# A change to a kernel

A Trainium2 kernel in Tile for eight cores. Each change is traced through the code before it is run; then its result is given, and at the end why.

## The inputs

From the reference program:

~~~python
kernel_name = 'mk_adaln_d1_jaxref_r2_3463e7'
~~~

The reference program's inputs, by name, type and shape, before any split over the cores:

~~~text
L0_attn_x: bfloat16 [4, 2048, 512]
L0_attn_Wq: bfloat16 [512, 512]
L0_attn_bq: bfloat16 [512]
L0_attn_Wk: bfloat16 [512, 512]
L0_attn_bk: bfloat16 [512]
L0_attn_Wv: bfloat16 [512, 512]
L0_attn_bv: bfloat16 [512]
L0_attn_Wo: bfloat16 [512, 512]
L0_attn_bo: bfloat16 [512]
L0_ffn_Wg: bfloat16 [512, 16]
L0_ffn_bg: bfloat16 [16]
L0_ffn_W1: bfloat16 [16, 512, 2048]
L0_ffn_b1: bfloat16 [16, 2048]
L0_ffn_W2: bfloat16 [16, 2048, 512]
L0_ffn_b2: bfloat16 [16, 512]
L0_c: bfloat16 [4, 512]
L0_wmod: bfloat16 [512, 3072]
~~~

## The kernel

This version passes the check below.

~~~python
import concourse.bass as bass
from concourse import mybir
from concourse.bass import IndirectOffsetOnAxis
BF = mybir.dt.bfloat16
F32 = mybir.dt.float32
I32 = mybir.dt.int32
I16 = mybir.dt.int16
U32 = mybir.dt.uint32
ALU = mybir.AluOpType
ACTF = mybir.ActivationFunctionType
AX = mybir.AxisListType
GROUPS = [list(range(8))]
ROW = 259
SCALE = 1.0 / 32 ** 0.5
EPS = 1e-5
ALL = ("core_a", "core_b", "hbm")
def input_shard_spec():
    return {
        "L0_wmod": (None, ALL),
        "L0_attn_Wq": (None, "hbm"),
        "L0_attn_Wk": (None, ("core_a", "core_b")),
        "L0_attn_Wv": (None, "hbm"),
        "L0_attn_Wo": (("core_a", "core_b"), None),
        "L0_ffn_W1": (ALL, None, None),
        "L0_ffn_b1": (ALL, None),
        "L0_ffn_W2": (ALL, None, None),
        "L0_ffn_b2": (ALL, None),
    }
def kernel(tc, ins, outs):
    nc = tc.nc
    V, S, G, T, SY = nc.vector, nc.scalar, nc.gpsimd, nc.tensor, nc.sync
    x4 = ins["L0_attn_x"]
    xflat = x4.rearrange("b l d -> (b l) d")
    out = outs[0].rearrange("b l d -> (b l) d")
    pid = nc.partition_id()
    xg = nc.dram_tensor("xg", [8192, ROW], I32)
    def after(later, earlier, why):
        tc.add_manual_dep(
            later.ins, earlier.ins.name,
            mybir.DependencyInfo(mybir.DependencyClass.Sync, mybir.DependencyReason.DATA), reason=why)
    with (
        tc.sbuf_pool(name="const", bufs=1) as cp,
        tc.sbuf_pool(name="wts", bufs=1) as wp,
        tc.psum_pool(name="ps", bufs=1) as ps,
    ):
        att = tc.sbuf_pool(name="att", bufs=2)
        kp = att.__enter__()
        S.preload_act_table_set("natural_log_exp_and_others")
        def early(shape, dt, name):
            return kp.tile(shape, dt, name=name, bufs=1)
        def tp_ps(shape, dt=BF):
            return ps.tile(shape, dt, name="tp", tag="tp", bufs=2)
        def mm_ps(shape, dt=F32):
            return ps.tile(shape, dt, name="mm", tag="mm", bufs=3)
        def sm_ps(shape, dt=F32):
            return ps.tile(shape, dt, name="sm", tag="sm", bufs=2)
        def load(eng, shape, name, src, dt=BF, pool=None):
            t = early(shape, dt, name) if pool is None else pool.tile(shape, dt, name=name)
            eng.dma_start(out=t[:], in_=src)
            return t
        def cols_of(name):
            return ins[name].rearrange("(t p) d -> p t d", p=128)
        c_sb = load(SY, [4, 512], "c_sb", ins["L0_c"][:, :])
        Wkq = load(S, [128, 4, 128], "Wkq", cols_of("L0_attn_Wk"))
        Wqh = load(S, [128, 4, 256], "Wqh", cols_of("L0_attn_Wq"))
        vr = early([40, 128], BF, "vr")
        SY.dma_start(out=vr[32:36, :], in_=ins["L0_attn_bq"].rearrange("(t p) -> t p", p=128))
        SY.dma_start(out=vr[36:40, :], in_=ins["L0_attn_bv"].rearrange("(t p) -> t p", p=128))
        SY.dma_start(out=vr[0:32, :], in_=ins["L0_ffn_b1"].rearrange("e (t p) -> (e t) p", p=128))
        wm = load(S, [128, 4, 384], "wm", cols_of("L0_wmod"))
        xt = early([128, 8, 512], BF, "xt")
        xv = xflat.rearrange("(j k p) d -> p j k d", k=8, p=128)
        def load_x(lo, hi, dep=None):
            d = SY.dma_start(out=xt[:, lo:hi, :], in_=xv[:, lo:hi, bass.ds(pid, 1), :])
            if dep is not None:
                after(d, dep, "later segments come behind the modulation")
        Woo = load(SY, [128, 512], "Woo", ins["L0_attn_Wo"][:, :])
        load_x(0, 2)
        Wvh = load(SY, [128, 4, 256], "Wvh", cols_of("L0_attn_Wv"))
        S_sb = load(SY, [64, 512], "S_sb", x4.rearrange("b (n s) d -> (b n) s d", s=128)[:, 0, :])
        bo1 = early([1, 512], BF, "bo1")
        Wg = cp.tile([128, 4, 16], BF, name="Wg")
        bg4 = early([4, 16], BF, "bg4")
        b2r = cp.tile([1, 2, 512], BF, name="b2r")
        def late_loads(dep):
            load_x(4, 8, dep)
            SY.dma_start(out=bo1[:], in_=ins["L0_attn_bo"].rearrange("(o d) -> o d", o=1))
            SY.dma_start(out=Wg[:], in_=ins["L0_ffn_Wg"].rearrange("(t p) e -> p t e", p=128))
            SY.dma_start(out=bg4[:], in_=ins["L0_ffn_bg"].rearrange("(o d) -> o d", o=1).to_broadcast([4, 16]))
            SY.dma_start(out=b2r[:], in_=ins["L0_ffn_b2"].rearrange("(o e) d -> o e d", o=1))
        W1s = [wp.tile([128, 4, 2048], BF, name="W1_%d" % e, bufs=1) for e in range(2)]
        W2s = [wp.tile([128, 16, 512], BF, name="W2_%d" % e, bufs=1) for e in range(2)]
        def load_w1(e, dep):
            for t in range(4):
                d = SY.dma_start(out=W1s[e][:, t, :], in_=ins["L0_ffn_W1"][e, t * 128:(t + 1) * 128, :])
                after(d, dep, "weights come behind the attention's loads")
        def load_w2(e, dep):
            for t in range(4):
                d = SY.dma_start(
                    out=W2s[e][:, t * 4:(t + 1) * 4, :],
                    in_=ins["L0_ffn_W2"][e, t * 512:(t + 1) * 512, :].rearrange("(t p) d -> p t d", p=128))
                after(d, dep, "weights come behind the attention's loads")
        def band(t, pat, lo, width, cm):
            G.affine_select(out=t, in_=t, pattern=pat, compare_op=ALU.is_ge, fill=0.0, base=lo, channel_multiplier=cm)
            G.affine_select(out=t, in_=t, pattern=[[-st, n] for st, n in pat], compare_op=ALU.is_ge, fill=0.0,
                            base=width - 1 - lo, channel_multiplier=-cm)
        ident = cp.tile([128, 128], BF, name="ident")
        with tc.high_priority():
            for one in (ident,):
                G.memset(one[:], 1.0)
                G.affine_select(out=one[:], in_=one[:], pattern=[[-1, 128]], compare_op=ALU.is_equal,
                                fill=0.0, base=0, channel_multiplier=1)
        warm = cp.tile([128, 512], BF, name="warm")
        V.memset(warm[:], 0.0)
        aside = ps.tile([128, 512], F32, name="aside", tag="ix", bufs=1)
        wps, ips = aside[:, 0:448], aside[0:32, 448:512]
        for i in range(6):
            T.matmul(wps, lhsT=warm[:, 0:128], rhs=warm[:, 0:448], start=True, stop=True)
        triu = cp.tile([128, 128], BF, name="triu")
        G.memset(triu[:], 1.0)
        G.affine_select(out=triu[:], in_=triu[:], pattern=[[1, 128]], compare_op=ALU.is_gt,
                        fill=0.0, base=0, channel_multiplier=-1)
        triun = cp.tile([128, 128], BF, name="triun")
        G.tensor_scalar(triun[:], triu[:], -1.0, None, op0=ALU.mult)
        nones = cp.tile([128, 128], BF, name="nones")
        G.memset(nones[:], -1.0)
        iorep = cp.tile([128, 2, 32, 16], I16, name="iorep")
        ones = cp.tile([128, 128], BF, name="ones")
        G.memset(ones[:], 1.0)
        epsb = cp.tile([128, 1], F32, name="epsb")
        G.memset(epsb[:], EPS)
        zer = cp.tile([128, 64], F32, name="zer")
        G.memset(zer[:], 0.0)
        iota_i = cp.tile([128, 128], I32, name="iota_i")
        G.iota(iota_i[:], pattern=[[1, 128]], base=0, channel_multiplier=0)
        selT = cp.tile([4, 4, 128], BF, name="selT")
        G.tensor_copy(selT[:], ident[0:4, 0:4].unsqueeze(2).to_broadcast([4, 4, 128]))
        bsel = cp.tile([4, 64], BF, name="bsel")
        G.memset(bsel[:], 1.0)
        band(bsel[:], [[1, 64]], 0, 16, -16)
        moff = cp.tile([4, 64], BF, name="moff")
        G.tensor_scalar(moff[:], bsel[:], -1.0, 1e30, op0=ALU.add, op1=ALU.mult)
        pid2 = cp.tile([128, 2], I32, name="pid2")
        V.tensor_copy(pid2[:], iota_i[:, bass.ds(pid * 2, 2)])
        own = cp.tile([64, 8, 1], BF, name="own")
        V.tensor_copy(own[:], ident[0:64, 0:64].rearrange("p (j k) -> p j k", k=8)[:, :, bass.ds(pid, 1)])
        selh = cp.tile([64, 8, 128], BF, name="selh")
        prow_i = cp.tile([128, 1], I32, name="prow_i")
        G.iota(prow_i[:], pattern=[[0, 1]], base=1, channel_multiplier=1)
        prow = cp.tile([128, 1], F32, name="prow")
        G.tensor_copy(prow[:], prow_i[:])
        G.tensor_copy(iorep[:, 0], iota_i[:, 0:32].unsqueeze(2).to_broadcast([128, 32, 16]))
        G.tensor_scalar(iorep[:, 1], iorep[:, 0], 32.0, None, op0=ALU.mult)
        blkf = cp.tile([128, 64], BF, name="blkf")
        G.tensor_copy(blkf[:], iota_i[:, 0:64])
        shift = cp.tile([32, 4, 128], BF, name="shift")
        G.memset(shift[:], 1.0)
        G.affine_select(out=shift[:], in_=shift[:], pattern=[[-32, 4], [1, 128]], compare_op=ALU.is_equal,
                        fill=0.0, base=0, channel_multiplier=-1)
        shift128 = cp.tile([32, 4, 128], BF, name="shift128")
        G.tensor_scalar(shift128[:], shift[:], 128.0, None, op0=ALU.mult)
        ET = mybir.EngineType
        order = tc.manual_schedule(engines={ET.PE, ET.DVE, ET.Activation, ET.Pool})
        order.__enter__()
        def rstd_of(dst, var, n, P=128):
            lnv = kp.tile([P, n], F32, name="lnv%d" % n, bufs=4)
            S.activation(lnv[:], var, ACTF.Ln, bias=epsb[0:P, :])
            S.activation(dst, lnv[:], ACTF.Exp, scale=-0.5)
        Mb = early([128, 8, 257], BF, "Mb")
        Nb = early([128, 8, 257], BF, "Nb")
        Mloc = early([128, 257], BF, "Mloc")
        Nloc = early([128, 257], BF, "Nloc")
        mod = early([128, 8, 12], F32, "mod")
        mymod = early([128, 3, 4], F32, "mymod")
        cc0 = tc.collective(replica_groups=GROUPS, shared_outs=[mod[:], Mb[:], Nb[:]], sems=3)
        cc = cc0.__enter__()
        modv = mod[:].rearrange("p r (k b) -> p (r k) b", b=4)
        nv = Nb[:].rearrange("p (c h) f -> p c h f", h=2)
        def ncols(it):
            return nv[:, :, it // 2, (it % 2) * 128:(it % 2) * 128 + 128]
        def mcol(i):
            return modv[:, 4 * i:4 * i + 4, :]
        cps0 = sm_ps([128, 4, 4], BF)
        for t in range(4):
            T.transpose(cps0[:, t, :], c_sb[:, t * 128:(t + 1) * 128], ident[0:4, 0:4])
        es = early([128, 4, 4], F32, "es")
        S.activation(es[:], cps0[:], ACTF.Exp, scale=-1.0)
        V.tensor_scalar(es[:], es[:], 1.0, None, op0=ALU.add)
        V.reciprocal(es[:], es[:])
        sT = early([128, 4, 4], F32, "sT")
        V.tensor_tensor(sT[:], es[:], cps0[:], op=ALU.mult)
        s2 = early([128, 4, 2, 4], BF, "s2")
        V.tensor_copy(s2[:, :, 0, :], sT[:])
        V.tensor_tensor(s2[:, :, 1, :], sT[:], s2[:, :, 0, :], op=ALU.subtract)
        vps = tp_ps([128, 40])
        T.transpose(vps[:], vr[:], ident[0:40, 0:40])
        vcol = cp.tile([128, 40], F32, name="vcol")
        S.copy(vcol[:], vps[:])
        b8 = cp.tile([128, 8], BF, name="b8")
        V.tensor_copy(b8[:], vcol[:, 32:40])
        def keep_warm(n):
            for _ in range(n):
                T.matmul(wps, lhsT=warm[:, 0:128], rhs=warm[:, 0:448], start=True, stop=True)
        def product(dst, left, right, bias, loc, sem):
            p = mm_ps([128, 257])
            for it in range(2):
                for et in range(4):
                    T.matmul(p[:, it * 128:(it + 1) * 128], lhsT=left[:, et, it * 128:(it + 1) * 128], rhs=right[:, et, :],
                             start=et == 0, stop=et == 3)
            for et in range(4):
                T.matmul(p[:, 256:257], lhsT=right[:, et, :], rhs=b8[:, bias + et:bias + et + 1], start=et == 0, stop=et == 3)
            S.copy(loc[:], p[:])
            return cc.remote_dma_broadcast_einops(dst[:], loc[:], remote_sem=sem, repeat="R p f -> S p R f")
        inc_m = product(Mb, Wqh, Wkq, 0, Mloc, cc.sems[1])
        mps = sm_ps([128, 3, 2, 4])
        for k in range(3):
            for t in range(4):
                T.matmul(mps[:, k, :, :].rearrange("p s b -> p (s b)"), lhsT=wm[:, t, k * 128:(k + 1) * 128],
                         rhs=s2[:, t, :, :].rearrange("p s b -> p (s b)"), start=t == 0, stop=t == 3)
        load_x(2, 4, V.tensor_reduce(mymod[:], mps[:].rearrange("p k s b -> p k b s"), axis=AX.X, op=ALU.add))
        inc_mod = cc.remote_dma_broadcast_einops(
            mod[:], mymod[:].rearrange("p k b -> p (k b)"), remote_sem=cc.sems[0], repeat="R p f -> S p R f")
        wop = tp_ps([128, 4, 128])
        for et in range(4):
            T.transpose(wop[:, et, :], Woo[:, et * 128:(et + 1) * 128], ident[:])
        WoTo = early([128, 4, 128], BF, "WoTo")
        mvs = early([128, 8, 2], F32, "mvs")
        rs1 = early([128, 8], F32, "rs1")
        xhs = {}
        hT = early([128, 4, 8, 128], BF, "hT")
        def ln1_stats(j):
            st = kp.tile([128, 6], F32, name="st", bufs=4)
            V.bn_stats(st[:], xt[:, j, :])
            V.bn_aggr(mvs[:, j, :], st[:])
        def ln1_xh(j, eng):
            xhs[j] = kp.tile([128, 512], BF, name="xh", bufs=6)
            eng.tensor_scalar(xhs[j][:], xt[:, j, :], mvs[:, j, 0:1], rs1[:, j:j + 1], op0=ALU.subtract, op1=ALU.mult)
        def ln1_t(j):
            p = tp_ps([128, 4, 128])
            for t in range(4):
                T.transpose(p[:, t, :], xhs[j][:, t * 128:(t + 1) * 128], ident[:])
            return p
        def ln1_part(j, eng, p, ts):
            b = j // 2
            for t in ts:
                sc, bi = ca1[:, t, b:b + 1], modv[:, t, b:b + 1]
                if eng is S:
                    S.activation(hT[:, t, j, :], p[:, t, :], ACTF.Identity, bias=bi, scale=sc)
                else:
                    V.tensor_scalar(hT[:, t, j, :], p[:, t, :], sc, bi, op0=ALU.mult, op1=ALU.add)
        ca1 = cp.tile([128, 4, 4], F32, name="ca1")
        cb1 = cp.tile([128, 4, 4], F32, name="cb1")
        cbT = cp.tile([128, 4, 4], BF, name="cbT")
        sbT = cp.tile([128, 4, 4], BF, name="sbT")
        gT = cp.tile([128, 2, 4, 4], BF, name="gT")
        gab = early([4, 512], BF, "gab")
        def pair_rstd(j):
            rstd_of(rs1[:, j:j + 2], mvs[:, j:j + 2, 1], 2)
        V.tensor_copy(WoTo[:], wop[:])
        ln1_stats(0)
        ln1_stats(1)
        inc_n = product(Nb, Wvh, WoTo, 4, Nloc, cc.sems[2])
        pair_rstd(0)
        stS = kp.tile([64, 6], F32, name="stS")
        V.bn_stats(stS[:], S_sb[:])
        mvS = kp.tile([64, 2], F32, name="mvS")
        V.bn_aggr(mvS[:], stS[:])
        rsS = kp.tile([64, 1], F32, name="rsS")
        rstd_of(rsS[:], mvS[:, 1:2], 1, 64)
        ln1_xh(0, V)
        ln1_xh(1, V)
        V.tensor_scalar(S_sb[:], S_sb[:], mvS[:, 0:1], rsS[:], op0=ALU.subtract, op1=ALU.mult)
        t0, t1 = ln1_t(0), ln1_t(1)
        G.tensor_copy(selh[:], own[:].to_broadcast([64, 8, 128]))
        pS = sm_ps([128, 4, 64], BF)
        for t in range(4):
            T.transpose(pS[:, t, :], S_sb[:, t * 128:(t + 1) * 128], ident[0:64, 0:64])
        cc.wait_inc(cc.sems[0], inc_mod, acquire=[mod[:]])
        V.tensor_scalar(ca1[:], mcol(1), 1.0, None, op0=ALU.add)
        ln1_part(0, V, t0, range(4))
        ln1_part(1, S, t1, range(4))
        keep_warm(4)
        cc.wait_inc(cc.sems[1], inc_m, acquire=[Mb[:]])
        kb = cp.tile([128, 4], F32, name="kb")
        got_m = V.tensor_scalar(kb[:], Mb[:].rearrange("p (c h) f -> p c h f", h=2)[:, :, 0, 256], SCALE, None, op0=ALU.mult)
        late_loads(got_m)
        load_w1(0, got_m)
        load_w2(0, got_m)
        load_w1(1, got_m)
        hST = early([128, 4, 64], BF, "hST")
        hSf = early([128, 4, 4, 16], F32, "hSf")
        V.tensor_tensor(hSf[:], pS[:].rearrange("p t (b n) -> p t b n", b=4),
                        ca1[:].unsqueeze(3).to_broadcast([128, 4, 4, 16]), op=ALU.mult)
        V.tensor_tensor(hST[:].rearrange("p t (b n) -> p t b n", b=4), hSf[:],
                        mcol(0).unsqueeze(3).to_broadcast([128, 4, 4, 16]), op=ALU.add)
        g2 = modv.rearrange("p (w z) b -> p w z b", w=2)[:, :, 8:12, :]
        gm = early([128, 2, 4, 4], F32, "gm")
        gs = early([128, 2, 4, 4], F32, "gs")
        V.scalar_tensor_tensor(gm[:], g2, -1.0, g2, op0=ALU.mult, op1=ALU.max)
        V.tensor_scalar(gs[:], g2, 0.0, -0.5, op0=ALU.is_ge, op1=ALU.add)
        V.tensor_scalar(gm[:], gm[:], 0.25, 2.0, op0=ALU.max, op1=ALU.mult)
        V.tensor_tensor(gT[:], gm[:], gs[:], op=ALU.mult)
        WgB = cp.tile([128, 4, 4, 16], BF, name="WgB")
        G.tensor_scalar(cb1[:], mcol(4), 1.0, None, op0=ALU.add)
        G.tensor_copy(sbT[:], mcol(3))
        G.tensor_copy(cbT[:], cb1[:])
        for b in range(4):
            G.tensor_tensor(WgB[:, b, :, :], Wg[:], cb1[:, :, b:b + 1].to_broadcast([128, 4, 16]), op=ALU.mult)
        qTs = {}
        def mblock(it, jt):
            return Mb[:, 2 * jt + it // 2, (it % 2) * 128:(it % 2) * 128 + 128]
        def q_half(p, b, half, k):
            if half == 0 and k == 0:
                qTs[b] = kp.tile([128, 4, 256], BF, name="qT", bufs=3)
            jt = 2 * half + k
            for it in range(4):
                T.matmul(p[:, k, :], lhsT=mblock(it, jt),
                         rhs=hT[:, it, 2 * b:2 * b + 2, :].rearrange("p a s -> p (a s)"), start=it == 0, stop=it == 3)
        def q_out(p, b, half):
            for k in range(2):
                jt = 2 * half + k
                S.activation(qTs[b][:, jt, :], p[:, k, :], ACTF.Identity, bias=kb[:, jt:jt + 1], scale=SCALE)
        def make_q(b, half):
            p = mm_ps([128, 2, 256])
            q_half(p, b, half, 0)
            q_half(p, b, half, 1)
            q_out(p, b, half)
        def softmax_a(sc, P, n, tag):
            nb = kp.tile([P, 1], F32, name="nb" + tag)
            V.tensor_reduce(nb[:], sc, axis=AX.X, op=ALU.max, negate=True)
            sm = kp.tile([P, 1], F32, name="smm" + tag)
            ex = kp.tile([P, n], F32, name="ex" + tag)
            S.activation(ex[:], sc, ACTF.Exp, bias=nb[:], accum_out=sm[:])
            return ex, sm
        def softmax_b(dst, ex, sm):
            V.reciprocal(sm[:], sm[:])
            V.tensor_scalar(dst, ex[:], sm[:], None, op0=ALU.mult)
        live = [dict() for _ in range(8)]
        def scores(a):
            d = live[a]
            ba, s = divmod(a, 2)
            sc = sm_ps([128, 128])
            for it in range(4):
                T.matmul(sc[:], lhsT=qTs[ba][:, it, s * 128:(s + 1) * 128], rhs=hT[:, it, a, :], start=it == 0, stop=it == 3)
            d["ex"], d["sm"] = softmax_a(sc[:], 128, 128, "a")
        make_q(0, 0)
        make_q(0, 1)
        ln1_stats(2)
        ln1_stats(3)
        pair_rstd(2)
        qsp = sm_ps([128, 4, 64])
        for jt in range(4):
            for it in range(4):
                T.matmul(qsp[:, jt, :], lhsT=mblock(it, jt), rhs=hST[:, it, :], start=it == 0, stop=it == 3)
        qS = early([128, 4, 64], BF, "qS")
        V.scalar_tensor_tensor(qS[:], qsp[:], SCALE, kb[:].unsqueeze(2).to_broadcast([128, 4, 64]), op0=ALU.mult, op1=ALU.add)
        gap = tp_ps([4, 512])
        for t in range(4):
            T.transpose(gap[:, t * 128:(t + 1) * 128], gT[:, 0, t, :], ident[:])
        scores(0)
        ln1_xh(2, V)
        ln1_xh(3, V)
        S.copy(gab[:], gap[:])
        gps = sm_ps([64, 64])
        for it in range(4):
            T.matmul(gps[:], lhsT=qS[:, it, :], rhs=hST[:, it, :], start=it == 0, stop=False)
        T.matmul(gps[:], lhsT=bsel[:], rhs=moff[:], start=False, stop=True)
        ag = early([64, 64], BF, "ag")
        exg, smg = softmax_a(gps[:], 64, 64, "g")
        t2 = ln1_t(2)
        gbcs = []
        def late_stats(e):
            ln1_stats(e)
            rstd_of(rs1[:, e:e + 1], mvs[:, e, 1:2], 1)
        def gate_rows(b):
            p = mm_ps([128, 512])
            T.matmul(p[:], lhsT=selT[:, b, :], rhs=gab[:], start=True, stop=True)
            gbc = early([128, 512], BF, "gbc%d" % b)
            if b == 0:
                V.tensor_copy(gbc[:], p[:])
            else:
                S.copy(gbc[:], p[:])
            gbcs.append(gbc)
        cc.wait_inc(cc.sems[2], inc_n, acquire=[Nb[:]])
        cc0.__exit__(None, None, None)
        vsp = mm_ps([64, 512])
        for it in range(4):
            T.matmul(vsp[:], lhsT=hST[:, it, :], rhs=ncols(it), start=it == 0, stop=it == 3)
        late_stats(4)
        keep_warm(1)
        softmax_b(ag[:], exg, smg)
        vS = early([64, 512], BF, "vS")
        S.copy(vS[:], vsp[:])
        nbp = sm_ps([1, 512], BF)
        for c in range(4):
            T.transpose(nbp[:, c * 128:(c + 1) * 128], Nb[:, 2 * c, 256:257], ident[:])
        rrow = early([1, 512], BF, "rrow")
        agp = sm_ps([64, 64], BF)
        T.transpose(agp[:], ag[:], ident[0:64, 0:64])
        at0 = kp.tile([128, 128], BF, name="at")
        softmax_b(at0[:], live[0]["ex"], live[0]["sm"])
        agT = early([64, 64], BF, "agT")
        V.tensor_copy(agT[:], agp[:])
        V.scalar_tensor_tensor(rrow[:], nbp[:], 2.0, bo1[:], op0=ALU.mult, op1=ALU.add)
        p = sm_ps([128, 128], BF)
        T.transpose(p[:], at0[:], ident[:])
        atT0 = kp.tile([128, 128], BF, name="atT")
        S.copy(atT0[:], p[:])
        keep_warm(1)
        t3 = ln1_t(3)
        ln1_part(3, S, t3, range(4))
        g8 = mm_ps([64, 512])
        T.matmul(g8[:], lhsT=bsel[:], rhs=gab[:], start=True, stop=True)
        ga8 = early([64, 512], BF, "ga8")
        S.copy(ga8[:], g8[:])
        gate_rows(0)
        ln1_part(2, S, t2, range(4))
        R = early([64, 512], BF, "R")
        def head_rows():
            rp8 = mm_ps([64, 512])
            T.matmul(rp8[:], lhsT=ones[0:1, 0:64], rhs=rrow[:], start=True, stop=False)
            T.matmul(rp8[:], lhsT=agT[:], rhs=vS[:], start=False, stop=True)
            V.tensor_tensor(R[:], rp8[:], ga8[:], op=ALU.mult)
        tab = cp.tile([4, 3, 512], BF, name="tab")
        def table_row(k):
            src = (cbT[:], sbT[:], gT[:, 1])[k]
            p = tp_ps([4, 512])
            for t in range(4):
                T.transpose(p[:, t * 128:(t + 1) * 128], src[:, t, :], ident[:])
            S.copy(tab[:, k, :], p[:])
        lhi = cp.tile([4, 16], BF, name="lhi")
        llo = cp.tile([4, 16], BF, name="llo")
        def gate_bias():
            lps = sm_ps([4, 16])
            for it in range(4):
                T.matmul(lps[:], lhsT=sbT[:, it, :], rhs=Wg[:, it, :], start=it == 0, stop=it == 3)
            lrow = cp.tile([4, 16], F32, name="lrow")
            V.tensor_tensor(lrow[:], lps[:], bg4[:], op=ALU.add)
            V.tensor_copy(lhi[:], lrow[:])
            V.tensor_tensor(llo[:], lrow[:], lhi[:], op=ALU.subtract)
        xr = cp.tile([128, 8, ROW], I32, name="xr")
        Ejs = [cp.tile([128, 8], U32, name="E%d" % j) for j in range(8)]
        mk = cp.tile([128, 2, 64], BF, name="mk")
        cum = cp.tile([128, 2, 65], BF, name="cum")
        G.memset(cum[:, 0, 0:1], -4.0)
        G.memset(cum[:, 1, 0:1], 4.0)
        G.memset(cum[0:1, 1, 0:1], 5.0)
        metas = [xr[:, j, 256:259].bitcast(F32) for j in range(8)]
        x1s = [xr[:, j, 0:256].bitcast(BF) for j in range(8)]
        def attend(a, atT, v):
            op = mm_ps([128, 512])
            T.matmul(op[:], lhsT=ident[:], rhs=xt[:, a, :], start=True, stop=False)
            T.matmul(op[:], lhsT=selh[:, a, :], rhs=R[:], start=False, stop=False)
            T.matmul(op[:], lhsT=atT[:], rhs=v[:], start=False, stop=True)
            return op
        def values(a):
            vp = mm_ps([128, 512])
            for it in range(4):
                T.matmul(vp[:], lhsT=hT[:, it, a, :], rhs=ncols(it), start=it == 0, stop=it == 3)
            return vp
        def gated(a, vp):
            v = kp.tile([128, 512], BF, name="v")
            V.tensor_tensor(v[:], vp[:], gbcs[a // 2][:], op=ALU.mult)
            return v
        def first_tick():
            head_rows()
            vp = values(0)
            ln1_xh(4, V)
            v = gated(0, vp)
            scores(1)
            late_stats(5)
            op = attend(0, atT0, v)
            S.copy(x1s[0], op[:])
            te = ln1_t(4)
            ln1_part(4, V, te, (2, 3))
            normal(1)
            ln1_part(4, S, te, (0, 1))
            make_q(1, 0)
        def normal(a):
            live[a]["at"] = kp.tile([128, 128], BF, name="at")
            softmax_b(live[a]["at"][:], live[a]["ex"], live[a]["sm"])
        def tick(t):
            a, ba = t, t // 2
            d = live[a]
            b = t - 1 if t >= 1 else None
            c = t - 2 if t >= 2 else None
            e = t + 4 if t < 4 else None
            if t > 1:
                normal(t)
            at = d["at"]
            if e is not None:
                ln1_xh(e, V)
            if c is not None:
                second_t(c)
            if t < 6:
                qp = mm_ps([128, 2, 256])
                q_half(qp, t // 2 + 1, t % 2, 0)
                q_half(qp, t // 2 + 1, t % 2, 1)
            p = tp_ps([128, 128])
            T.transpose(p[:], at[:], ident[:])
            atT = kp.tile([128, 128], BF, name="atT")
            S.copy(atT[:], p[:])
            if t < 6:
                q_out(qp, t // 2 + 1, t % 2)
            if b is not None:
                second_stats(b)
            if t in (5, 7):
                route_pos(t - 5, 2)
                route_keys(t - 5, 2)
                route_first(t - 5, 2)
            if t == 6:
                route_second(0, 2)
            if 0 < t < 3:
                late_stats(t + 5)
            vp = values(a)
            if e is not None:
                te = ln1_t(e)
                ln1_part(e, S, te, (0, 1))
            v = gated(a, vp)
            if b is not None:
                second_norm(b)
            if c is not None:
                logits(c)
            if t < 7:
                scores(a + 1)
            op = attend(a, atT, v)
            if c is not None:
                choose(c)
            S.copy(x1s[a], op[:])
            if e is not None:
                ln1_part(e, V, te, (2, 3))
            if t == 1:
                gate_bias()
            if c is not None:
                V.reciprocal(metas[c][:, 2:3], live[c]["sm2"][:])
                send_rows(c)
            if t in (1, 3, 5):
                gate_rows((t + 1) // 2)
            if t == 4:
                route_mask(0, 2)
            if t == 6:
                route_mask(2, 2)
                slot_sums(0, 2)
            if t == 7:
                route_second(2, 2)
            if t >= 5:
                arrive(t - 5)
                bases(2, None)
        def second_t(c):
            xh2T = kp.tile([128, 4, 128], BF, name="xh2T")
            p = tp_ps([128, 4, 128])
            for q in range(4):
                T.transpose(p[:, q, :], live[c]["xh2"][:, q * 128:(q + 1) * 128], ident[:])
            S.copy(xh2T[:], p[:])
            live[c]["xh2T"] = xh2T
        def second_stats(b):
            st = kp.tile([128, 6], F32, name="st", bufs=4)
            V.bn_stats(st[:], x1s[b])
            V.bn_aggr(metas[b][:, 0:2], st[:])
            rstd_of(metas[b][:, 1:2], metas[b][:, 1:2], 1)
        def logits(c):
            lp = sm_ps([128, 16])
            for q in range(4):
                T.matmul(lp[:], lhsT=live[c]["xh2T"][:, q, :], rhs=WgB[:, c // 2, q, :], start=q == 0, stop=False)
            T.matmul(lp[:], lhsT=selT[:, c // 2, :], rhs=lhi[:], start=False, stop=False)
            T.matmul(lp[:], lhsT=selT[:, c // 2, :], rhs=llo[:], start=False, stop=True)
            live[c]["lp"] = lp
        def choose(c):
            lp = live[c]["lp"]
            m8 = kp.tile([128, 8], F32, name="m8")
            i8 = kp.tile([128, 8], U32, name="i8", bufs=3)
            V.max_with_indices(m8[:], i8[:], lp[:])
            nm = kp.tile([128, 1], F32, name="nm")
            V.tensor_scalar(nm[:], m8[:, 0:1], -1.0, None, op0=ALU.mult)
            ex2 = kp.tile([128, 16], F32, name="ex2")
            sm2 = kp.tile([128, 1], F32, name="sm2")
            S.activation(ex2[:], lp[:], ACTF.Exp, bias=nm[:], accum_out=sm2[:])
            live[c]["sm2"] = sm2
            live[c]["inc"] = cc.remote_dma_broadcast_einops(
                Ejs[c][:], i8[:, 0:1], remote_sem=cc.sems[c], repeat="R p f -> S p (R f)")
        def tail():
            second_t(6)
            second_stats(7)
            logits(6)
            choose(6)
            slot_sums(2, 2)
            second_norm(7)
            V.reciprocal(metas[6][:, 2:3], live[6]["sm2"][:])
            second_t(7)
            route_mask(4, 2)
            route_pos(4, 2)
            logits(7)
            route_keys(4, 2)
            choose(7)
            send_rows(6)
            route_first(4, 2)
            V.reciprocal(metas[7][:, 2:3], live[7]["sm2"][:])
            send_rows(7)
            table_row(0)
            route_second(4, 2, True)
            table_row(1)
            slot_sums(4, 2)
            arrive(3)
            bases(1, live[4]["seen"])
            route_mask(6, 2)
            table_row(2)
            route_pos(6, 2)
            route_keys(6, 2)
            route_first(6, 2)
            route_second(6, 2, True)
            slot_sums(6, 2)
            for j in range(4, 8):
                arrive(j)
            bases(2, live[6]["seen"])
        def second_norm(b):
            live[b]["xh2"] = kp.tile([128, 512], BF, name="xh2", bufs=3)
            V.tensor_scalar(live[b]["xh2"][:], x1s[b], metas[b][:, 0:1], metas[b][:, 1:2], op0=ALU.subtract, op1=ALU.mult)
        def send_rows(c):
            live[c]["incx"] = cc.remote_dma_broadcast_einops(
                xg[c * 1024:(c + 1) * 1024, :], xr[:, c, :], remote_sem=cc.sems[8 + c], repeat="R p f -> S (R p) f")
        def route_mask(j, n):
            w, bl = 8 * n, slice(8 * j, 8 * (j + n))
            for k in range(n):
                cc.wait_inc(cc.sems[j + k], live[j + k]["inc"], acquire=[Ejs[j + k][:]])
                live[j]["seen"] = V.tensor_tensor(
                    mk[:, :, 8 * (j + k):8 * (j + k + 1)], Ejs[j + k][:].unsqueeze(1).to_broadcast([128, 2, 8]),
                    pid2[:].unsqueeze(2).to_broadcast([128, 2, 8]), op=ALU.is_equal)
            for e in range(2):
                V.tensor_tensor_scan(cum[:, e, 8 * j + 1:8 * j + w + 1], mk[:, e, bl], zer[:, 0:w],
                                     cum[:, e, 8 * j:8 * j + 1], op0=ALU.add, op1=ALU.add)
        def route_pos(j, n):
            w, bl = 8 * n, slice(8 * j, 8 * (j + n))
            rp = sm_ps([128, 2, w])
            for e, (tri, one) in enumerate(((triun, nones), (triu, ones))):
                T.matmul(rp[:, e, :], lhsT=tri[:], rhs=mk[:, e, bl], start=True, stop=False)
                T.matmul(rp[:, e, :], lhsT=one[:], rhs=cum[:, e, bl], start=False, stop=True)
            live[j]["pos"] = rp
        def route_keys(j, n):
            w, bl = 8 * n, slice(8 * j, 8 * (j + n))
            ks = kp.tile([128, 2, w], F32, name="ks", bufs=1)
            V.tensor_tensor(ks[:], live[j]["pos"][:], mk[:, :, bl], op=ALU.mult)
            ki = kp.tile([128, w], I16, name="ki", bufs=1)
            V.scalar_tensor_tensor(ki[:], ks[:, 0, :], -1.0, ks[:, 1, :], op0=ALU.add, op1=ALU.add)
            hi = kp.tile([128, w], I16, name="hi", bufs=1)
            V.tensor_scalar(hi[:], ki[:], -32, None, op0=ALU.bitwise_and)
            lo = kp.tile([128, w], I16, name="lo", bufs=1)
            V.tensor_scalar(lo[:], ki[:], 31, None, op0=ALU.bitwise_and)
            live[j]["hl"] = hi, lo
        def route_first(j, n):
            w = 8 * n
            hi, lo = live[j]["hl"]
            oh = kp.tile([128, 32, w], BF, name="oh", bufs=1)
            V.tensor_tensor(oh[:], hi[:].unsqueeze(1).to_broadcast([128, 32, w]), iorep[:, 1, :, 0:w], op=ALU.is_equal)
            A = kp.tile([128, 32, w], BF, name="A", bufs=1)
            V.tensor_tensor(A[:], lo[:].unsqueeze(1).to_broadcast([128, 32, w]), iorep[:, 0, :, 0:w], op=ALU.is_equal)
            live[j]["A"], live[j]["oh"] = A, oh
        def route_second(j, n, aside=False):
            w, bl = 8 * n, slice(8 * j, 8 * (j + n))
            oh = live[j]["oh"]
            Bm = kp.tile([128, 64, w], BF, name="Bm", bufs=1)
            V.tensor_tensor(Bm[:, 32:64, :], oh[:], blkf[:, bl].unsqueeze(1).to_broadcast([128, 32, w]), op=ALU.mult)
            if aside:
                S.activation(Bm[:, 0:32, :], oh[:], ACTF.Copy, scale=prow[:])
            else:
                V.tensor_scalar(Bm[:, 0:32, :], oh[:], prow[:], None, op0=ALU.mult)
            live[j]["B"] = Bm
        def slot_sums(j, n):
            A, Bm = live[j]["A"], live[j]["B"]
            for i in range(8 * n):
                T.matmul(ips, lhsT=A[:, :, i], rhs=Bm[:, :, i], start=j + i == 0, stop=j + n == 8 and i == 8 * n - 1)
        def arrive(j):
            xgj = xg[j * 1024:(j + 1) * 1024, :]
            cc.wait_inc(cc.sems[8 + j], live[j]["incx"], acquire=[xgj])
        pieces = iter(range(32))
        def bases(n, behind):
            for _, c in zip(range(n), pieces):
                base(c, behind)
        def base(c, behind):
            rows = slice(c * 256, (c + 1) * 256)
            d = SY.dma_start(out=out[rows, :], in_=xg[rows, 0:256].bitcast(BF), cond=(pid == 0))
            if behind is not None:
                after(d, behind, "base rows come behind the exchange")
        with tc.collective(replica_groups=GROUPS, shared_outs=[xg[:, :]] + [e[:] for e in Ejs], sems=16) as cc:
            first_tick()
            for t in range(1, 8):
                tick(t)
            tail()
        b2bc = []
        for e in range(2):
            p = sm_ps([128, 512])
            T.matmul(p[:], lhsT=ones[0:1, :], rhs=b2r[:, e, :], start=True, stop=True)
            row = cp.tile([128, 512], BF, name="b2bc%d" % e)
            S.copy(row[:], p[:])
            b2bc.append(row)
        slb = cp.tile([32, 2, 8, 4], BF, name="slb")
        V.tensor_copy(slb[:], ips.rearrange("p (v q h) -> p v q h", v=2, h=4))
        ip2 = sm_ps([128, 8])
        for h in range(4):
            T.matmul(ip2[:], lhsT=shift[:, h, :], rhs=slb[:, 0, :, h], start=h == 0, stop=False)
        for h in range(4):
            T.matmul(ip2[:], lhsT=shift128[:, h, :], rhs=slb[:, 1, :, h], start=False, stop=h == 3)
        bad = cp.tile([128, 8], F32, name="bad")
        V.tensor_scalar(bad[:], ip2[:], 0.5, 16384.0, op0=ALU.is_lt, op1=ALU.mult)
        idx = cp.tile([128, 8], I32, name="idx")
        V.scalar_tensor_tensor(idx[:], ip2[:], -1.0, bad[:], op0=ALU.add, op1=ALU.add)
        att.__exit__(None, None, None)
        late = tc.sbuf_pool(name="late", bufs=2, reuse_waits="tile")
        kp = late.__enter__()
        keep_warm(3)
        gts = []
        for q in range(8):
            gt = kp.tile([128, ROW], I32, name="gt%d" % q, bufs=1)
            after(G.memset(gt[:], 0), live[6]["seen"], "gathers' tiles come behind the routing's sends")
            gts.append(gt)
        for q in range(8):
            gath = G.indirect_dma_start(out=gts[q][:], out_offset=None, in_=xg[:, :],
                                        in_offset=IndirectOffsetOnAxis(ap=idx[:, q:q + 1], axis=0),
                                        bounds_check=8191, oob_is_err=False)
            bases(1, gath)
        bases(32, gath)
        load_w2(1, gath)
        bti = cp.tile([128, 8], I32, name="bti")
        V.tensor_scalar(bti[:], idx[:], 11, None, op0=ALU.arith_shift_right)
        ohb = cp.tile([128, 8, 4], BF, name="ohb")
        V.tensor_tensor(ohb[:], bti[:].unsqueeze(2).to_broadcast([128, 8, 4]),
                        iota_i[:, 0:4].unsqueeze(1).to_broadcast([128, 8, 4]), op=ALU.is_equal)
        obT = cp.tile([4, 8, 128], BF, name="obT")
        def batch_rows(lo, hi):
            obp = tp_ps([4, 8, 128])
            for q in range(lo, hi):
                T.transpose(obp[:, q, :], ohb[:, q, :], ident[:])
            V.tensor_copy(obT[:, lo:hi, :], obp[:, lo:hi, :])
        batch_rows(0, 1)
        idall = kp.tile([128, 8, 8], I32, name="idall", bufs=1)
        yas = [kp.tile([128, 8, 512], BF, name="ya%d" % q, bufs=1) for q in range(8)]
        metaq = [gt[:, 256:259].bitcast(F32) for gt in gts]
        xqs = [gt[:, 0:256].bitcast(BF) for gt in gts]
        blocks = [dict() for _ in range(8)]
        def selected(q, k, p):
            T.matmul(p[:], lhsT=obT[:, q, :], rhs=tab[:, k, :], start=True, stop=True)
            return p
        def modulated(q):
            pc = selected(q, 0, sm_ps([128, 512]))
            pb = selected(q, 1, sm_ps([128, 512]))
            cbt = kp.tile([128, 512], BF, name="cbt")
            S.copy(cbt[:], pc[:])
            sbt = kp.tile([128, 512], BF, name="sbt")
            S.copy(sbt[:], pb[:])
            xq = kp.tile([128, 512], BF, name="xq")
            V.tensor_scalar(xq[:], xqs[q], metaq[q][:, 0:1], metaq[q][:, 1:2], op0=ALU.subtract, op1=ALU.mult)
            h1 = kp.tile([128, 512], BF, name="h1")
            V.tensor_tensor(h1[:], xq[:], cbt[:], op=ALU.mult)
            blocks[q]["h2"] = kp.tile([128, 512], BF, name="h2")
            V.tensor_tensor(blocks[q]["h2"][:], h1[:], sbt[:], op=ALU.add)
        def turned(q):
            p = tp_ps([128, 4, 128])
            for t in range(4):
                T.transpose(p[:, t, :], blocks[q]["h2"][:, t * 128:(t + 1) * 128], ident[:])
            blocks[q]["hT"] = kp.tile([128, 4, 128], BF, name="hT", bufs=3)
            S.copy(blocks[q]["hT"][:], p[:])
        def gains(q):
            pg = selected(q, 2, sm_ps([128, 512]))
            gbt = kp.tile([128, 512], F32, name="gbt", bufs=2)
            S.activation(gbt[:], pg[:], ACTF.Copy, scale=metaq[q][:, 2:3])
            z = kp.tile([128, 512], F32, name="z", bufs=2)
            V.tensor_tensor(z[:], gbt[:], b2bc[q // 4][:], op=ALU.mult)
            V.tensor_tensor(z[:], z[:], xqs[q], op=ALU.add)
            blocks[q]["gbt"], blocks[q]["z"] = gbt, z
        def hidden(q, hg):
            e = q // 4
            p = mm_ps([128, 4, 128])
            for h in range(4):
                ht = hg * 4 + h
                for t in range(4):
                    T.matmul(p[:, h, :], lhsT=W1s[e][:, t, ht * 128:(ht + 1) * 128], rhs=blocks[q]["hT"][:, t, :],
                             start=t == 0, stop=t == 3)
            for h in range(4):
                ht = hg * 4 + h
                bcol = vcol[:, e * 16 + ht:e * 16 + ht + 1]
                if hg % 2:
                    S.activation(blocks[q]["aT"][:, ht, :], p[:, h, :], ACTF.Relu, bias=bcol)
                else:
                    V.tensor_scalar(blocks[q]["aT"][:, ht, :], p[:, h, :], bcol, 0.0, op0=ALU.add, op1=ALU.max)
        incs = []
        def rows_out(q, lo, hi):
            if lo == 0 and hi > 0:
                cc.wait_inc(cc.sems[q], incs[q], acquire=[yas[q][:]] + ([idall[:]] if q == 0 else []))
            for r in range(lo, hi):
                sc_i = G.indirect_dma_start(out=out[:, :], out_offset=IndirectOffsetOnAxis(ap=idall[:, r, q:q + 1], axis=0),
                                            in_=yas[q][:, r, :], in_offset=None, bounds_check=8191, oob_is_err=False)
                tc.declare_no_dep(sc_i.ins, group="sc", reason="rows of distinct tokens")
                tc.add_to_no_dep_group("sc", sc_i.ins)
        with tc.collective(replica_groups=GROUPS, shared_outs=[idall[:]] + [y[:] for y in yas], sems=8) as cc:
            modulated(0)
            batch_rows(1, 8)
            keep_warm(4)
            turned(0)
            keep_warm(2)
            for q in range(8):
                blocks[q]["aT"] = kp.tile([128, 16, 128], BF, name="aT")
                hidden(q, 0)
                hidden(q, 1)
                if q < 7:
                    modulated(q + 1)
                hidden(q, 2)
                hidden(q, 3)
                gains(q)
                if q < 7:
                    turned(q + 1)
                p = mm_ps([128, 512])
                for ht in range(16):
                    T.matmul(p[:], lhsT=blocks[q]["aT"][:, ht, :], rhs=W2s[q // 4][:, ht, :], start=ht == 0, stop=ht == 15)
                y1 = kp.tile([128, 512], F32, name="y1")
                V.tensor_tensor(y1[:], p[:], blocks[q]["gbt"][:], op=ALU.mult)
                y2 = kp.tile([128, 512], BF, name="y2")
                V.tensor_tensor(y2[:], y1[:], blocks[q]["z"][:], op=ALU.add)
                split = {0: 0, 1: 0, 2: 1, 3: 3}.get(q, 4)
                if q >= 1:
                    rows_out(q - 1, 0, split)
                inc = 0
                if q == 0:
                    inc += cc.remote_dma_broadcast_einops(idall[:], idx[:], remote_sem=cc.sems[0], repeat="R p f -> S p R f")
                inc += cc.remote_dma_broadcast_einops(yas[q][:], y2[:], remote_sem=cc.sems[q], repeat="R p f -> S p R f")
                incs.append(inc)
                if q >= 1:
                    rows_out(q - 1, split, 8)
            rows_out(7, 0, 8)
            order.__exit__(None, None, None)
        late.__exit__(None, None, None)
~~~

## The check

Each version is built for the chip and then run in the instruction-level simulator with its race detector on. The run must end, and the outputs must be finite and agree with the reference within bounds. A version can fail by a data race, a semaphore race, a deadlock, NaN or inf, wrong values, a read of memory that it has not written, or a refusal by the build. The simulator fills memory that was never written with NaN and refuses most reads of bytes that still belong to an earlier tile. Tile gives a tile its slot at its first write; tiles of one tag take their slots in the order in which the code first writes them, while other ready work may be reordered; a deadlock over slots is found when the kernel is built.

## Change 1, to the kernel above

~~~diff
--- before.py
+++ after.py
@@ -157,6 +157,8 @@
         G.memset(shift[:], 1.0)
         G.affine_select(out=shift[:], in_=shift[:], pattern=[[-32, 4], [1, 128]], compare_op=ALU.is_equal,
                         fill=0.0, base=0, channel_multiplier=-1)
+        ohb = cp.tile([128, 8, 96], BF, name="ohb")
+        G.memset(ohb[:], 0.0)
         shift128 = cp.tile([32, 4, 128], BF, name="shift128")
         G.tensor_scalar(shift128[:], shift[:], 128.0, None, op0=ALU.mult)
         ET = mybir.EngineType
@@ -421,13 +423,13 @@
             T.matmul(rp8[:], lhsT=ones[0:1, 0:64], rhs=rrow[:], start=True, stop=False)
             T.matmul(rp8[:], lhsT=agT[:], rhs=vS[:], start=False, stop=True)
             V.tensor_tensor(R[:], rp8[:], ga8[:], op=ALU.mult)
-        tab = cp.tile([4, 3, 512], BF, name="tab")
+        tab = cp.tile([96, 512], BF, name="tab")
         def table_row(k):
             src = (cbT[:], sbT[:], gT[:, 1])[k]
             p = tp_ps([4, 512])
             for t in range(4):
                 T.transpose(p[:, t * 128:(t + 1) * 128], src[:, t, :], ident[:])
-            S.copy(tab[:, k, :], p[:])
+            S.copy(tab[32 * k:32 * k + 4, :], p[:])
         lhi = cp.tile([4, 16], BF, name="lhi")
         llo = cp.tile([4, 16], BF, name="llo")
         def gate_bias():
@@ -721,12 +723,12 @@
         load_w2(1, gath)
         bti = cp.tile([128, 8], I32, name="bti")
         V.tensor_scalar(bti[:], idx[:], 11, None, op0=ALU.arith_shift_right)
-        ohb = cp.tile([128, 8, 4], BF, name="ohb")
-        V.tensor_tensor(ohb[:], bti[:].unsqueeze(2).to_broadcast([128, 8, 4]),
-                        iota_i[:, 0:4].unsqueeze(1).to_broadcast([128, 8, 4]), op=ALU.is_equal)
-        obT = cp.tile([4, 8, 128], BF, name="obT")
+        V.tensor_tensor(ohb[:].rearrange("p q (g c) -> p q g c", g=3)[:, :, :, 0:4],
+                        bti[:].unsqueeze(2).unsqueeze(3).to_broadcast([128, 8, 3, 4]),
+                        iota_i[:, 0:4].unsqueeze(1).unsqueeze(1).to_broadcast([128, 8, 3, 4]), op=ALU.is_equal)
+        obT = cp.tile([96, 8, 128], BF, name="obT")
         def batch_rows(lo, hi):
-            obp = tp_ps([4, 8, 128])
+            obp = tp_ps([96, 8, 128])
             for q in range(lo, hi):
                 T.transpose(obp[:, q, :], ohb[:, q, :], ident[:])
             V.tensor_copy(obT[:, lo:hi, :], obp[:, lo:hi, :])
@@ -737,35 +739,36 @@
         xqs = [gt[:, 0:256].bitcast(BF) for gt in gts]
         blocks = [dict() for _ in range(8)]
         def selected(q, k, p):
-            T.matmul(p[:], lhsT=obT[:, q, :], rhs=tab[:, k, :], start=True, stop=True)
+            T.matmul(p[:], lhsT=obT[32 * k:32 * k + 4, q, :], rhs=tab[32 * k:32 * k + 4, :], start=True, stop=True)
             return p
         def modulated(q):
             pc = selected(q, 0, sm_ps([128, 512]))
             pb = selected(q, 1, sm_ps([128, 512]))
+            pg = selected(q, 2, ps.tile([128, 512], F32, name="pg", tag="ix", bufs=1) if q else mm_ps([128, 512]))
             cbt = kp.tile([128, 512], BF, name="cbt")
             S.copy(cbt[:], pc[:])
             sbt = kp.tile([128, 512], BF, name="sbt")
             S.copy(sbt[:], pb[:])
+            gbt = kp.tile([128, 512], F32, name="gbt", bufs=2)
+            S.activation(gbt[:], pg[:], ACTF.Copy, scale=metaq[q][:, 2:3])
             xq = kp.tile([128, 512], BF, name="xq")
             V.tensor_scalar(xq[:], xqs[q], metaq[q][:, 0:1], metaq[q][:, 1:2], op0=ALU.subtract, op1=ALU.mult)
             h1 = kp.tile([128, 512], BF, name="h1")
             V.tensor_tensor(h1[:], xq[:], cbt[:], op=ALU.mult)
             blocks[q]["h2"] = kp.tile([128, 512], BF, name="h2")
             V.tensor_tensor(blocks[q]["h2"][:], h1[:], sbt[:], op=ALU.add)
+            blocks[q]["gbt"] = gbt
+        def base_rows(q):
+            z = kp.tile([128, 512], F32, name="z", bufs=2)
+            V.tensor_tensor(z[:], blocks[q]["gbt"][:], b2bc[q // 4][:], op=ALU.mult)
+            V.tensor_tensor(z[:], z[:], xqs[q], op=ALU.add)
+            blocks[q]["z"] = z
         def turned(q):
             p = tp_ps([128, 4, 128])
             for t in range(4):
                 T.transpose(p[:, t, :], blocks[q]["h2"][:, t * 128:(t + 1) * 128], ident[:])
             blocks[q]["hT"] = kp.tile([128, 4, 128], BF, name="hT", bufs=3)
             S.copy(blocks[q]["hT"][:], p[:])
-        def gains(q):
-            pg = selected(q, 2, sm_ps([128, 512]))
-            gbt = kp.tile([128, 512], F32, name="gbt", bufs=2)
-            S.activation(gbt[:], pg[:], ACTF.Copy, scale=metaq[q][:, 2:3])
-            z = kp.tile([128, 512], F32, name="z", bufs=2)
-            V.tensor_tensor(z[:], gbt[:], b2bc[q // 4][:], op=ALU.mult)
-            V.tensor_tensor(z[:], z[:], xqs[q], op=ALU.add)
-            blocks[q]["gbt"], blocks[q]["z"] = gbt, z
         def hidden(q, hg):
             e = q // 4
             p = mm_ps([128, 4, 128])
@@ -804,7 +807,7 @@
                     modulated(q + 1)
                 hidden(q, 2)
                 hidden(q, 3)
-                gains(q)
+                base_rows(q)
                 if q < 7:
                     turned(q + 1)
                 p = mm_ps([128, 512])
~~~

### Trace

1. The hunks in order.
 - Constants: new `ohb` in `cp`, [128, 8, 96] BF, 1536 bytes per partition, zeroed by `G.memset`.
 - `tab` goes from [4, 3, 512] to [96, 512]; `table_row(k)` writes partitions 32k..32k+3.
 - The late `ohb` [128, 8, 4] goes; the `is_equal` now writes a strided view with a three-fold repeat. `obT` and `obp` grow to 96 partitions.
 - `selected` takes partitions 32k..32k+3 of both operands. `modulated` gains `pg` (tag "ix", or "mm" for q = 0) and the `gbt` activation. `gains` becomes `base_rows`, without the matmul and the activation.
 - The loop calls `base_rows(q)` in place of `gains(q)`. No semaphore changes.

2. Who writes `ohb`? `G.memset(ohb[:], 0.0)` covers all 768 elements of each partition. Then `V.tensor_tensor(ohb[:].rearrange("p q (g c) -> p q g c", g=3)[:, :, :, 0:4], ...)` writes columns 0..3, 32..35 and 64..67 of each q. The transposes read all 96 columns, so columns 4..31, 36..63 and 68..95 come from the memset. Both writes are on the same named tile, so Tile orders Pool, then Vector, then PE. No byte is unwritten.

3. Is that Vector instruction encodable? The output's free dims are [96, 8], [32, 3], [1, 4]; `bti` gives [1, 8], [0, 3], [0, 4]; `iota_i` gives [0, 8], [0, 3], [1, 4]. Each has at most three free dims besides the partition. The Trainium skill's page on DVE scalar operands gives the tensor-tensor layout three 3-D patterns, and an operand's partitions are carried separately, so three free dims fit. The `to_broadcast` shapes match: `bti` becomes [128, 8, 1, 1] and `iota_i` [128, 1, 1, 4]. Both inputs start at partition 0, so the two-quadrant hazard does not arise.

4. Values: a valid row, say idx = 5000, gives bti = 2, so columns 2, 34 and 66 are 1. A bad slot has idx = 16383, bti = 7, and matches none of 0..3: all zero, as in the earlier form.

5. Transposes: `T.transpose(obp[:, q, :], ohb[:, q, :], ident[:])` takes [128, 96] and gives [96, 128] in BF. `obp` is 8 * 128 * 2 = 2048 bytes per partition, exactly one bank under "tp". Runs are 128 two-byte elements, even and on a 4-byte boundary, so each lands at its address. `batch_rows(0, 1)` copies only q = 0, and `batch_rows(1, 8)` only 1..7; what is copied has been written. The later copy touches other columns of `obT` than `modulated(0)` reads.

6. Does `S.copy(tab[32 * k:32 * k + 4, :], p[:])` move partitions legally? Input starts at PSUM partition 0, output at SBUF partition 0, 32 or 64, with four partitions. The operand starts are separate, each on a quadrant boundary; the skill's Vector page treats input and output start quadrants separately, though for ScalarE the Trainium skill does not say outright that they may differ. The printed code shows nothing against it. A small doubt stays.

7. Matmul: `lhsT=obT[32 * k:32 * k + 4, q, :]` and `rhs=tab[32 * k:32 * k + 4, :]` start at the same partition: 0, 32, 64. K = 4, M = 128, N = 512 fp32, one bank. The skill's TensorE page puts the row tile where `lhsT` and `rhs` start, at a multiple of 32. `obT` row 32k + c is the one-hot for batch c; `tab` row 32k + c is the row of table k. Rows 4..31 of `tab` stay unwritten, but no access names them. All three `table_row` calls run in `tail()`, ahead on PE and ScalarE.

8. Now the three matmuls are in different row tiles and may overlap. Could they share a bank, which raises a collision? `pc` and `pb` take the two "sm" slots; `pg` takes an "mm" slot for q = 0 and "ix" after. Three live tiles, three banks. For q + 1, the "sm" slots wait for `S.copy` of `cbt` and `sbt` of q, so a matmul never meets the previous row tile's write. The tags add up to 2 + 3 + 2 + 1 = 8 banks.

9. The "ix" slot: `aside` holds it, through `wps` and `ips`. Its users run on to `keep_warm(4)` and `keep_warm(2)` inside the last collective. The first "ix" `pg` is in `modulated(1)`, called at q = 0 after `hidden(0, 1)`. No `keep_warm` follows, and `ips` was read by `V.tensor_copy(slb[:], ...)` long before. Does an access to `aside` come after its successor's first write? For q = 0, `mm_ps` is chosen, exactly because the two `keep_warm` calls follow. Closed by `if q else mm_ps([128, 512])`. The last warm matmul and `pg(1)` are both PE writes of one bank, the former across the full array with 32 matmuls of `hidden(0, 0)` and `hidden(0, 1)` behind it; PE completes matmuls in program order.

10. "mm" at the start: `pg(0)`, `hidden(0, 0)`, `hidden(0, 1)` take three slots; `hidden(0, 2)` needs `pg(0)`'s, freed by the `gbt` activation, which stands earlier in ScalarE's order than any ReLU. That activation needs gather 0 and `pg(0)` only. No cycle.

11. `gbt`, bufs=2. q = 0: `gbt(0)` in slot 0, then `gbt(1)` in slot 1 during the q = 0 trip, while `base_rows(0)` and y1 of 0 still read slot 0. At q = 3, `modulated(4)` writes `gbt(4)` into the slot of `gbt(2)`, whose last reader, y1 of 2, is a trip earlier on Vector and depends only on earlier work. At q = 7, `modulated` is skipped and `gbt(7)` came from the q = 6 trip. At most two are live, so ScalarE's in-order queue cannot block itself.

12. `pg` in "ix" from q = 2 on waits for the activation of `gbt(q-1)`; that activation waits at most for y1 of q - 3. All precede in code order.

13. `base_rows` reads `blocks[q]["gbt"]`, set at the end of `modulated(q)`. `z` keeps two buffers and its order. `gains` has no other caller. No remote send or wait is between the moved lines, so the increments in `incs` are unchanged.

14. Space in `cp`: `ohb` grows by 1472 bytes, `tab` shrinks from 3072 to 1024, and `obT` stays at 2048. The net is a reduction of 576 bytes. The late pool's tiles keep their sizes.

15. Weighing: no race, reuse fault or unwritten read was found. The riskiest new access is `pg` in the bank of `aside`, closed by the q = 0 exception together with the absence of warm matmuls after `modulated(1)`. What remains is a build rule on the partition-shifted copy or on row tiles at 32 and 64; the start partitions chosen fit the stated TensorE rule. The forecast is a pass.

Verdict before the run: it passes the check (chance of passing: 84 in 100).

### Result

The version passed the check.

## Why change 1 passed

A near version deadlocked:

~~~text
concourse.bass_interp.DeadlockException: Deadlock detected!
Tile pg_1511 (needed by I-1512, InstMatmult from kernel.py::742) is waiting for a slot of tag 'ix' of pool 'ps' (bufs=1); all of that tag's slots are held by aside_147.
If the tiles on a line above must be live at the same time, raise bufs= for their tag or give some of them another tag.
Core 0, ins I-1518, InstActivation from kernel.py::753 deadlocked waiting for instruction I-1512, InstMatmult from kernel.py::742 to complete in instruction I-1518
Core 0, ins I-1526, InstMatmult from kernel.py::733 deadlocked waiting for instruction I-1512, InstMatmult from kernel.py::742 to start in instruction I-1526
[cut]
~~~

From that version to this one:

~~~diff
--- before.py
+++ after.py
@@ -745,5 +745,5 @@
             pc = selected(q, 0, sm_ps([128, 512]))
             pb = selected(q, 1, sm_ps([128, 512]))
-            pg = selected(q, 2, ps.tile([128, 512], F32, name="pg", tag="ix", bufs=1))
+            pg = selected(q, 2, ps.tile([128, 512], F32, name="pg", tag="ix", bufs=1) if q else mm_ps([128, 512]))
             cbt = kp.tile([128, 512], BF, name="cbt")
             S.copy(cbt[:], pc[:])
~~~

The weakest place is `pg`'s claim on tag "ix", whose one slot (`bufs=1`) belongs to `aside`, the bank behind `wps` and `ips`. By the code, `aside`'s last users are `keep_warm(4)` and `keep_warm(2)`, which run after `modulated(0)`. A slot is released only after all accessors of its tile.

The line that keeps this right is `if q else mm_ps([128, 512])`. For q = 0, `pg` goes to "mm"; the first "ix" claim is in `modulated(1)`, after `hidden(0, 0)` and `hidden(0, 1)` and behind both `keep_warm` calls. `aside` can then be released.

The near version lacks that branch. Its message says `pg_1511`, needed by I-1512, waits for tag 'ix', "all of that tag's slots are held by aside_147", with an activation (I-1518) and a matmul (I-1526) behind it. The named tile is `modulated(0)`'s: the differing line changes `pg` for q = 0 alone, and I-1526, from line 733, is a transpose of `batch_rows`, which after a `pg` matmul is called only as `batch_rows(1, 8)`, right behind `modulated(0)`. `manual_schedule` fixes PE's order, so the `pg` matmul stands before the warm matmuls whose end would release `aside`. The message does not print the warm matmuls.

The single differing line removes the cycle. The three row tiles stay apart too: `pc`, `pb` and `pg` have separate banks.

The trace in hindsight. Step 9 decided it: the q = 0 exception, with no `keep_warm` after `modulated(1)`. Step 7's "Rows 4..31 of `tab` stay unwritten, but no access names them" is true but incomplete: rows 36..63 and 68..95 are unwritten as well, and none is named. Step 14 says "`tab` shrinks from 3072 to 1024" and nets 576 bytes less: 1472 - 2048 = -576, right. Step 6 left the shifted copy to partitions 32 and 64 in doubt; the build and simulator accept it, while no chip run is shown. Step 13 is false in "No remote send or wait is between the moved lines": for q of 1 and above, the `pg` matmul and the `gbt` activation move from trip q to trip q - 1, past that trip's `remote_dma_broadcast_einops` and, for q of 2 and above, the `wait_inc` call of `rows_out`. Its conclusion holds, because the sends and waits keep their own order and counts.

To carry over. When a new tile joins a one-slot tag under a manual schedule, find the last use of the tile holding the slot, helper calls included, and check that it precedes the new tile's first write on that engine.
